# A change to a kernel

A Trainium2 kernel in raw Bass. Each change is traced through the code before it is run; then its result is given, and at the end why.

## The inputs

The reference program's inputs, by name, type and shape:

~~~text
x: float32 [2, 2048, 512]
cond_1024: float32 [2, 512]
L0_cond_weight: float32 [512, 512]
L0_attn_w_qkv: float32 [512, 1536]
L0_attn_w_out: float32 [512, 512]
L0_cond2_Wx: float32 [512, 512]
L0_cond2_Wh: float32 [512, 512]
L0_cond2_b: float32 [512]
L0_ffn_W1: float32 [512, 2048]
L0_ffn_b1: float32 [2048]
L0_ffn_W2: float32 [2048, 512]
L0_ffn_b2: float32 [512]
~~~

## The kernel

This version passes the check below. Parts that the changes do not touch are left out, as marked.

~~~python
from contextlib import ExitStack
import concourse.bass as bass
from concourse import mybir
P = 128
F32 = mybir.dt.float32
F32R = mybir.dt.float32r
I32 = mybir.dt.int32
I8 = mybir.dt.int8
ALU = mybir.AluOpType
ACT = mybir.ActivationFunctionType
AX_X = mybir.AxisListType.X
NEG_INF = -1e30
EPS = 1e-8
STATE_TOLERANCE = 2.0 ** -17
KB = 1024
SPLIT = ("xT", "x1T", "cT", "q", "k", "oT")
SBUF_FROM, SBUF_TO = 16512, 229344
class Item:
    def __init__(self, name):
        self.name, self.use, self.split = name, None, None
        self.kind, self.w = name.rstrip("_")[:-1], int(name.rstrip("_")[-1])
class Plan:
# ... lines 23 to 25 left out
        self.last = False
        use, split = use0, split0
        for s, row in enumerate(self.slots):
# ... lines 29 to 35 left out
def block_kernel(nc, x, cond, w_cond, w_qkv, w_out, w_x, w_h, b_h, w1, b1, w2, b2, out):
    B, L, D = x.shape
    DC = D // P
    HEAD = 32
    GH = P // HEAD
    WIN = P
    TT = 2 * WIN
    BLK = TT // WIN
    NT = B * L // TT
    TPB = NT // B
    RUN = 32
    COLS = B * L // RUN
    CPB = COLS // B
    CPT = TT // RUN
    MAX_SWEEPS = CPB + 1
    F = w1.shape[1]
    FC = F // P
    TS = 4
    NF = RUN // TS
    HR = 4
    assert COLS == P and D == 512 and WIN == P and TPB % 2 == 0
    SCALE = float(HEAD) ** -0.5
    COND_SCALE = float(D) ** -0.5
    UNITS = BLK * DC
    x_tiles = x.rearrange("b l d -> (b l) d").rearrange("(n q p) d -> n p q d", q=BLK, p=P)
    out_by_run = out.rearrange("b l d -> (b l) d").rearrange("(p t) d -> p t d", t=RUN)
    residual = nc.dram_tensor("residual", (B * L, D), F32, kind="Internal").ap()
    res_tiles = residual.rearrange("(n q p) d -> n p q d", q=BLK, p=P)
    res_by_run = residual.rearrange("(p t) d -> p t d", t=RUN)
    xp_dram = nc.dram_tensor("xp_dram", (NT, P, DC * TT), F32, kind="Internal").ap()
    h_dram = nc.dram_tensor("h_dram", (RUN, P, DC * COLS), F32, kind="Internal").ap()
    def put(name, shape, at, dt=F32):
        n = 4
        for d in shape[1:]:
            n *= d
        assert SBUF_FROM + at + n <= SBUF_TO, (name, at + n)
        return nc.alloc_sbuf_tensor_at(name, shape, dt, offset=SBUF_FROM + at), at + n
    def pair(name, shape, at):
        hi, at = put(name + "_hi", shape, at, F32R)
        lo, at = put(name + "_lo", shape, at, F32R)
        return (hi, lo), at
    R1, R2 = 0, 64 * KB
    w_cond_s, a = pair("w_cond", [P, DC, D], R1)
    w_qkv_s, a = pair("w_qkv", [P, DC, 3 * D], a)
    assert a == R2
    w_out_s, a = pair("w_out", [P, DC, D], R2)
    w_x_s, a = pair("w_x", [P, DC, D], a)
    x_nat = [None, None]
    x_nat[0], a = put("x_nat0", [P, BLK, D], a)
    x_nat[1], a = put("x_nat1", [P, BLK, D], a)
    x1_nat, a = put("x1_nat", [P, BLK, D], a)
    xT, a = pair("xT", [P, DC, TT], a)
    cT_at = a
    cT, a = pair("cT", [P, DC, TT], a)
    k_at = a
    kT, a = pair("kT", [P, DC, 4, P], a)
    v_nat, a = put("v_nat", [P, 4, D], a)
    q_one, a = pair("q_one", [P, GH, DC, TT], a)
    own_at = a
    own_T, prev_T, probs = [], [], []
    for group, name, n in ((own_T, "own_T", 2), (prev_T, "prev_T", 2), (probs, "probs", 4)):
        if group is probs:
            probs_at = a
        for i in range(n):
            t, a = put(f"{name}{i}", [P, GH, P], a)
            group.append(t)
    stage_k, stage_v, stage_own, stage_probs = (put(name, [P, DC, D], at)[0] for name, at in (
        ("stage_k", k_at), ("stage_v", k_at + 4 * DC * D), ("stage_own", own_at), ("stage_probs", probs_at)))
    oT, a = pair("oT", [P, DC, P], a)
    ident, a = put("ident", [P, P], a)
    own_mask, a = put("own_mask", [P, P], a)
    prev_mask, a = put("prev_mask", [P, P], a)
    xp_stage, a = put("xp_stage", [P, DC, TT], a)
    mix_end = a
    w_sq = (x1_nat, xp_stage)
# ... lines 111 to 167 left out
    with ExitStack() as ctx:
        def sem(name):
            return ctx.enter_context(nc.semaphore(name))
        ps = ctx.enter_context(nc.psum_tensor("ps", [P, 8, 512], F32))
# ... lines 172 to 175 left out
        w_in = [sem(f"w_in{i}") for i in range(6)]
# ... lines 177 to 181 left out
        setup_gps = sem("setup_gps")
# ... lines 183 to 189 left out
        split_hi = sem("split_hi")
# ... lines 191 to 226 left out
        relu_done = sem("relu_done")
        hid_hi = sem("hid_hi")
        hid_split = sem("hid_split")
        hid_used = sem("hid_used")
        y_full = sem("y_full")
        y_ready = sem("y_ready")
        res_back = sem("res_back")
        res_b2 = sem("res_b2")
        y_stored = [sem("y_stored0"), sem("y_stored1")]
        SET_IDENT, SET_Q, SET_ALL = 10, 12, 14
        parts = [(stage_probs, w_cond, w_cond_s, 0), (stage_k, w_qkv, w_qkv_s, D), (stage_own, w_qkv, w_qkv_s, 0),
                 (stage_v, w_qkv, w_qkv_s, 2 * D), (stage_probs, w_out, w_out_s, 0), (stage_own, w_x, w_x_s, 0)]
        parts = [(src[:, :, :], w.rearrange("(c p) n -> p c n", p=P)[:, :, at:at + D],
                  [t[:, :, at:at + D] for t in dst]) for src, w, dst, at in parts]
        STAGED_AFTER = {4: 1, 5: 3}
        WEIGHTS = len(parts)
        LAG_T, LAG_V = 4, 5
        CREDIT = 4
        SLOTS = UNITS + LAG_V
        FL = 2
        H_AT = 12
        MID = [["v1_", "x1T0", "x1T1"], [], ["xp0"], ["xp1"], ["xT0", "xT1"], ["cT0"], ["cT1"], ["k0"],
               ["oT0", "k1"], ["q0"], ["q1"], ["out0"], ["oT1", "v0", "out1"]]
        FIRST = [["xT0", "xT1"], ["cT0"], ["cT1"], [], ["k0"], ["k1"], [], [],
                 ["oT0", "q0"], ["q1"], [], ["out0"], ["oT1", "v0", "out1"]]
        ENDING = [["v1_", "x1T0", "x1T1"], [], ["xp0"], [], [], ["xp1"], [], [],
                  ["oT0"], ["out0"], [], [], ["oT1", "out1"], ["x1T0_", "x1T1_"], ["xp0_", "xp1_"]]
        BEFORE = [["xT0", "xT1"], ["cT0", "cT1"], ["k0", "k1"], ["q0", "q1"], ["v0", "v1"]]
        TURNS = ("xT", "x1T")
        before = Plan(BEFORE, 0, 0, 0, 0)
        first = Plan(FIRST, 0, 0, before.uses, before.splits)
        mid = Plan(MID, 0, 0, 0, 0)
        USE0 = before.uses + first.uses - mid.uses
        SPLIT0 = before.splits + first.splits - mid.splits
        assert mid.uses % 2 == 0 and len(MID) == len(FIRST) == SLOTS
        def plan_of(n, kind):
            if kind == "first":
                return first
            plan = Plan(ENDING if kind == "last" else MID, n * (mid.uses // 2), n * mid.splits, USE0, SPLIT0)
            plan.last = kind == "last"
            return plan
        def steps_before(n, half):
            return n * 2 * UNITS + half * (DC + 1)
        def emptied(eng, plan, name):
            use = plan.items[name].use
            eng.wait_ge(work_empty[use % 2], 1 + plan.rounds + use // 2 + 1)
        def last_emptied(eng, plan):
            use = plan.use0 - 1
            eng.wait_ge(work_empty[use % 2], 1 + plan.rounds + use // 2 + 1)
        def all_tiles(eng, tile):
            tile(0, 0, "first", 0)
            with eng.Fori(0, (NT - 2) // 2) as it:
                tile(it * 2 + 1, 1, "mid", it + 1)
                tile(it * 2 + 2, 0, "mid", it + 1)
            tile(NT - 1, 1, "last", NT // 2)
        def scores_of(par, u):
            all_s = score_bank[u % 2].rearrange("p b (h k) -> p (b h) k", h=2)
            first, second = all_s[:, :, 0:P], all_s[:, :, P:2 * P]
            return (all_s, second, first) if par == 0 and u < DC else (all_s, first, second)
        LAST = plan_of(NT - 1, "last")
        block = ctx.enter_context(nc.Block())
        @block.sync
        def _(sp):
# ... lines 290 to 292 left out
                sp.sem_inc(h_out[j], 16)
            for i in range(2):
                sp.sem_inc(y_stored[i], 16)
            sp.dma_start(x_nat[0][:, :, :], x_tiles[0]).then_inc(x_in[0], 16)
            for i in range(4):
                sp.dma_start(parts[i][0], parts[i][1]).then_inc(w_in[i], 16)
            sp.dma_start(x_nat[1][:, :, :], x_tiles[1]).then_inc(x_in[1], 16)
            for i in range(4, WEIGHTS):
                sp.wait_ge(w_lo, STAGED_AFTER[i])
                sp.dma_start(parts[i][0], parts[i][1]).then_inc(w_in[i], 16)
            def store_xp(plan, name, n):
                emptied(sp, plan, name)
                sp.dma_start(xp_dram[bass.ds(n, 1)].rearrange("n p f -> (n p) f"),
                             xp_stage[:, :, :].rearrange("p c t -> p (c t)")).then_inc(xp_out, 16)
            def tile(n, par, kind, load):
                plan = plan_of(n, kind)
                if kind == "mid":
                    store_xp(plan, "xp1", n - 1)
                emptied(sp, plan, "out1")
                sp.dma_start(res_tiles[bass.ds(n, 1)].rearrange("n p q d -> (n p) q d"), x1_nat[:, :, :])\
                    .then_inc(res_out, 16)
                if load:
                    sp.dma_start(x_nat[par][:, :, :], x_tiles[bass.ds(n + 2, 1)].rearrange("n p q d -> (n p) q d"))\
                        .then_inc(x_in[par], 16)
            tile(0, 0, "first", True)
            with sp.Fori(0, (NT - 4) // 2) as it:
                tile(it * 2 + 1, 1, "mid", True)
                tile(it * 2 + 2, 0, "mid", True)
            tile(NT - 3, 1, "mid", True)
            tile(NT - 2, 0, "mid", False)
            sp.wait_ge(work_full, LAST.first_use + LAST.items["v1_"].use + 1)
            def load_xp(n):
                sp.dma_start(xp[:, :, n * CPT:(n + 1) * CPT, :],
                             xp_dram[n].rearrange("p (c n t) -> p c n t", c=DC, t=RUN)).then_inc(xp_in, 16)
            sp.dma_start(w_h_sb[:, :, :], w_h.rearrange("(c p) n -> p c n", p=P)).then_inc(w_h_in, 16)
            sp.wait_ge(xp_out, 16 + 16 * (NT - 2))
            for n in range(NT - 2):
                load_xp(n)
            tile(NT - 1, 1, "last", False)
            sp.wait_ge(res_out, 16 + 16 * NT)
            def load_h(n, signal):
                sp.dma_start(h_in_sb[:, :, :, :].rearrange("p t c n -> p t (c n)"),
                             h_dram[bass.ds(n * TS, TS)].rearrange("t p f -> p t f")).then_inc(signal, 16)
# ... lines 336 to 339 left out
            with sp.While(lambda: sp.snap(again)):
                s = sp.snap(sweep, min_val=0, max_val=MAX_SWEEPS)
                def store_states(tr):
                    for j in range(HR):
                        t = tr * HR + j
                        sp.wait_ge(h_done, DC + (s * RUN + t + 1) * DC)
                        sp.dma_start(h_dram[bass.ds(t, 1)].rearrange("t p f -> (t p) f"),
                                     states[:, j, :, :].rearrange("p c n -> p (c n)")).then_inc(h_out[j], 16)
                EARLY = 5
# ... lines 349 to 360 left out
            sp.wait_ge(scan_over, 1)
            def ffn_tile(n, first, last):
                if first:
                    sp.wait_ge(w2_lo, FC)
                sp.wait_ge(y_ready, 1 + n * TS)
                sp.dma_start(res_in[:, :, :], res_by_run[:, bass.ds(n * TS, TS), :]).then_inc(res_back, 16)
                if not last:
                    sp.wait_ge(h_lo, n + 1)
                    load_h(n + 1, h_in)
                for q in range(TS):
                    sp.wait_ge(y_ready, 1 + n * TS + q + 1)
                    sp.dma_start(out_by_run[:, bass.ds(n * TS + q, 1), :].rearrange("p t d -> p (t d)"), y_out[q % 2][:, :])\
                        .then_inc(y_stored[q % 2], 16)
            ffn_tile(0, True, False)
            with sp.Fori(0, (NF - 2) // 2) as it:
                ffn_tile(it * 2 + 1, False, False)
                ffn_tile(it * 2 + 2, False, False)
            ffn_tile(NF - 1, False, True)
            for i in range(2):
                sp.wait_ge(y_stored[i], 16 + 16 * NF * TS // 2)
        @block.gpsimd
        def _(gp):
            nc.gpsimd.memset(ident[:, :], 0.0).then_inc(setup_gps, 1)
            nc.gpsimd.memset(own_mask[:, :], 1.0).then_inc(setup_gps, 1)
            nc.gpsimd.memset(prev_mask[:, :], 1.0).then_inc(setup_gps, 1)
            nc.gpsimd.memset(own_pred[:, :], 1).then_inc(setup_gps, 1)
            nc.gpsimd.memset(ones[:, :], 1.0).then_inc(setup_gps, 1)
            nc.gpsimd.memset(v_nat[:, 3, :], 0.0).then_inc(setup_gps, 1)
            gp.wait_ge(setup_gps, 6)
            nc.gpsimd.affine_select(out=ident[:, :], in_=ident[:, :], compare_op=ALU.not_equal, fill=1.0,
                                    base=0, pattern=[[-1, P]], channel_multiplier=1).then_inc(setup_gps, 1)
            nc.gpsimd.affine_select(out=own_mask[:, :], in_=own_mask[:, :], compare_op=ALU.is_ge, fill=0.0,
                                    base=0, pattern=[[1, P]], channel_multiplier=-1).then_inc(setup_gps, 1)
            nc.gpsimd.affine_select(out=prev_mask[:, :], in_=prev_mask[:, :], compare_op=ALU.is_ge, fill=0.0,
                                    base=-1, pattern=[[-1, P]], channel_multiplier=1).then_inc(setup_gps, 1)
            nc.gpsimd.affine_select(out=own_pred[:, :], in_=own_pred[:, :], compare_op=ALU.is_ge, fill=0,
                                    base=0, pattern=[[-1, P]], channel_multiplier=1).then_inc(setup_gps, 1)
            for t in q_one:
                nc.gpsimd.memset(t[:, :, :, :].bitcast(F32), 0.0).then_inc(setup_gps, 1)
            gp.wait_ge(w_lo, 4)
            for t in kT:
                nc.gpsimd.memset(t[:, :, 3, :].bitcast(F32), 0.0).then_inc(setup_gps, 1)
            def tile(n, par, kind, half):
                for u in range(UNITS):
                    gp.wait_ge(inv_ready, n * UNITS + u + 1)
                    nc.gpsimd.tensor_tensor(probs[u % 4][:, :, :], probs[u % 4][:, :, :],
                                            row_inv[:, u % 4, :].unsqueeze(2).to_broadcast([P, GH, P]),
                                            ALU.mult).then_inc(norm_done, 1)
            all_tiles(gp, tile)
# ... lines 410 to 417 left out
            for k in range(DC):
                gp.wait_ge(w1_in[k % 2], 16 * (k // 2 + 1))
                nc.gpsimd.tensor_copy(w1_s[0][:, k, :], w1_stage[k % 2][:, :]).then_inc(w1_hi, 1)
                gp.wait_ge(w1_hi, k + 1)
                nc.gpsimd.tensor_tensor(w1_s[1][:, k, :], w1_stage[k % 2][:, :], w1_s[0][:, k, :].bitcast(F32),
                                        ALU.subtract).then_inc(w1_lo, 1)
                if k + 2 < DC:
                    gp.wait_ge(w1_lo, k + 1)
                    gp.dma_start(w1_stage[k % 2][:, :], w1[(k + 2) * P:(k + 3) * P, :]).then_inc(w1_in[k % 2], 16)
            for m in range(FC):
                gp.wait_ge(w2_hi, m + 1)
                nc.gpsimd.tensor_tensor(w2_s[1][:, m, :], w2_stage[m][:, :], w2_s[0][:, m, :].bitcast(F32),
                                        ALU.subtract).then_inc(w2_lo, 1)
            gp.wait_ge(b2_in, 16)
            with gp.Fori(0, NF) as n:
                gp.wait_ge(res_back, (n + 1) * 16)
                nc.gpsimd.tensor_tensor(res_in[:, :, :], res_in[:, :, :],
                                        b2_rows[:, :].unsqueeze(1).to_broadcast([P, TS, D]), ALU.add).then_inc(res_b2, 1)
        @block.scalar
        def _(act):
            for b in range(B):
                act.dma_start(cond_T[:, :, b], cond[b].rearrange("(c p) -> p c", p=P),
                              allow_slow_non_contiguous=True).then_inc(cond_in, 16)
            act.dma_start(bh_T[:, :], b_h.rearrange("(c p) -> p c", p=P), allow_slow_non_contiguous=True).then_inc(biases_in, 16)
            act.dma_start(b1_T[:, :], b1.rearrange("(c p) -> p c", p=P), allow_slow_non_contiguous=True).then_inc(biases_in, 16)
            act.nop().then_inc(exp_done, CREDIT)
            act.nop().then_inc(h_done, DC)
            act.nop().then_inc(relu_done, 4)
            def w_part(i):
                act.wait_ge(w_in[i], 16)
                nc.scalar.activation(parts[i][2][0], parts[i][0], ACT.Copy).then_inc(w_hi, 1)
            w_part(0)
            act.wait_ge(setup_dve, 3)
            nc.scalar.activation(demod[:, :, :], ys[:, :, :], ACT.Sqrt).then_inc(setup_act, 1)
            def full(plan, item):
                act.wait_ge(work_full, plan.first_use + item.use + 1)
            def emit(plan, item, n, par):
                name, w = item.kind, item.w
                if name == "oT":
                    act.wait_ge(pv_done, CREDIT + n * UNITS + (w + 1) * DC)
                    nc.scalar.activation(oT[0][:, :, :], o_bank, ACT.Copy).then_inc(split_hi, 1)
                    return
                if name == "out":
                    return
                full(plan, item)
                bank = work_bank[item.use % 2]
                if name == "xT":
                    for j in range(2):
                        last = nc.scalar.activation(xT[0][:, 2 * w + j, :], bank[:, j * TT:(j + 1) * TT], ACT.Copy,
                                                    scale=ys_now[:, 2 * w + j:2 * w + j + 1])
                    last.then_inc(split_hi, 1)
                elif name == "cT":
                    for j in range(2):
                        last = nc.scalar.activation(cT[0][:, 2 * w + j, :], bank[:, j * TT:(j + 1) * TT], ACT.Copy,
                                                    scale=demod_now[:, 2 * w + j:2 * w + j + 1])
                    last.then_inc(split_hi, 1)
                elif name == "x1T":
                    nc.scalar.activation(xT[0][:, 2 * w:2 * w + 2, :], bank.rearrange("p (c t) -> p c t", c=2),
                                         ACT.Copy).then_inc(split_hi, 1)
                elif name == "q":
                    for r in range(GH):
                        rows = slice(r * HEAD, (r + 1) * HEAD)
                        last = nc.scalar.activation(q_one[0][rows, r, 2 * w:2 * w + 2, :],
                                                    bank[rows, :].rearrange("p (g t) -> p g t", g=2), ACT.Copy)
                    last.then_inc(split_hi, 1)
                elif name == "k":
                    nc.scalar.activation(kT[0][:, 2 * w:2 * w + 2, 2 * par:2 * par + 2, :],
                                         bank.rearrange("p (g s t) -> p g s t", g=2, s=2), ACT.Copy)\
                        .then_inc(split_hi, 1)
                elif name == "v":
                    nc.scalar.activation(v_nat[:, 2 * par + w, :], bank, ACT.Copy).then_inc(work_empty[item.use % 2], 1)
                elif name == "xp":
                    if w == 0 and not plan.last:
                        act.wait_ge(xp_out, 16 * n)
                    for j in range(2):
                        c = 2 * w + j
                        if plan.last:
                            k = NT - 1 if item.name[-1] == "_" else NT - 2
                            dst = xp[:, c, k * CPT:(k + 1) * CPT, :].rearrange("p n t -> p (n t)")
                        else:
                            dst = xp_stage[:, c, :]
                        last = nc.scalar.activation(dst, bank[:, j * TT:(j + 1) * TT], ACT.Identity,
                                                    bias=bh_T[:, c:c + 1])
                    last.then_inc(work_empty[item.use % 2], 1)
            act.wait_ge(now_set, 1)
            act.wait_ge(biases_in, 32)
            for i, row in enumerate(before.slots):
                if i == 2:
                    for part in (1, 2, 3):
                        w_part(part)
                    act.wait_ge(w_lo, 4)
                if i == 3:
                    act.wait_ge(setup_gps, SET_Q)
                for item in row:
                    emit(before, item, 0, 0)
            w_part(4)
            w_part(5)
            act.wait_ge(setup_gps, SET_ALL)
            def tile(n, par, kind, half):
                plan = plan_of(n, kind)
                for s in range(len(plan.slots)):
                    row = plan.slots[s]
                    if kind != "last" and s == plan.items["xT0"].slot:
                        act.wait_ge(now_set, n + 2)
                    if row and row[0].name[:2] == "oT":
                        emit(plan, row[0], n, par)
                        row = row[1:]
                    if s > 0 or kind == "first":
                        for item in row:
                            if item.kind in TURNS:
                                emit(plan, item, n, 1 - par)
                        row = [item for item in row if item.kind not in TURNS]
                    if s < UNITS:
                        U = n * UNITS + s
                        act.wait_ge(max_ready, U + 1)
                        act.wait_ge(turn_done, CREDIT + U + 1 - 4)
                        for r in range(GH):
                            last = nc.scalar.activation(
                                probs[s % 4][:, r, :], scores_of(par, s)[1][:, r, :], ACT.Exp,
                                bias=neg_max[:, s % 4, r:r + 1], scale=SCALE, accum_out=row_sum[:, s % 4, r:r + 1])
                        last.then_inc(exp_done, 1)
                    for item in row:
                        emit(plan, item, n, par if item.name == "v1_" else 1 - par)
            all_tiles(act, tile)
            act.wait_ge(flag_ready, 1)
# ... lines 543 to 545 left out
            with act.While(lambda: act.snap(again)):
                s = act.snap(sweep, min_val=0, max_val=MAX_SWEEPS)
                with act.Fori(0, RUN // HR) as tr:
                    for j in range(HR):
                        G = s * RUN + tr * HR + j
# ... lines 551 to 557 left out
            act.wait_ge(scan_over, 1)
            def h_part(n, par, first=False):
                if not first:
                    act.wait_ge(h_in, n * 16)
                nc.scalar.activation(h_s[par][0][:, :, :, :].rearrange("p t c n -> p (t c n)"),
                                     h_in_sb[:, :, :, :].rearrange("p t c n -> p (t c n)"), ACT.Copy).then_inc(h_hi, 1)
            def ffn_tile(n, par, first, last):
                for m in range(FC):
                    if first and m < FC // 2:
                        if m == 0:
                            act.wait_ge(w2_in, 16 * FC)
                        for c in (2 * m, 2 * m + 1):
                            nc.scalar.activation(w2_s[0][:, c, :], w2_stage[c][:, :], ACT.Copy).then_inc(w2_hi, 1)
                    act.wait_ge(hid_full, n * FC + m + 1)
                    act.wait_ge(hid_split, 2 + n * FC + m - 1)
# ... lines 573 to 585 left out
        def _(dve):
            step = [0]
            def then(ins):
                step[0] += 1
                ins.then_inc(setup_dve, 1)
                dve.wait_ge(setup_dve, step[0])
# ... lines 592 to 600 left out
            nc.vector.memset(before_tile[:, :], 0.0)
            dve.wait_ge(w_in[0], 16)
            for i, sq in enumerate(w_sq):
                half = stage_probs[:, 2 * i:2 * i + 2, :].rearrange("p a b -> p (a b)")
# ... lines 605 to 609 left out
            def w_rest(i):
                dve.wait_ge(w_hi, i + 1)
                nc.vector.tensor_tensor(parts[i][2][1], parts[i][0], parts[i][2][0].bitcast(F32),
                                        ALU.subtract).then_inc(w_lo, 1)
            w_rest(0)
            dve.wait_ge(setup_pe, 1)
# ... lines 616 to 626 left out
            def lo_part(plan, item, n, par):
                name, w = item.kind, item.w
                if name == "out":
                    dve.wait_ge(work_full, plan.first_use + item.use + 1)
                    if w == 0:
                        dve.wait_ge(res_out, 16 + n * 16)
                    nc.vector.tensor_tensor(x1_nat[:, w, :], work_bank[item.use % 2], x_nat[par][:, w, :], ALU.add)\
                        .then_inc(work_empty[item.use % 2], 1)
                    return
                if item.split is None:
                    return
                dve.wait_ge(split_hi, plan.first_split + item.split + 1)
                if name == "oT":
                    nc.vector.tensor_tensor(oT[1][:, :, :], o_bank, oT[0][:, :, :].bitcast(F32), ALU.subtract)\
                        .then_inc(o_ready, 1)
                    return
                bank = work_bank[item.use % 2]
                if name == "x1T":
                    last = nc.vector.tensor_tensor(xT[1][:, 2 * w:2 * w + 2, :], bank.rearrange("p (c t) -> p c t", c=2),
                                                   xT[0][:, 2 * w:2 * w + 2, :].bitcast(F32), ALU.subtract)
                elif name == "q":
                    for r in range(GH):
                        rows = slice(r * HEAD, (r + 1) * HEAD)
                        last = nc.vector.tensor_tensor(q_one[1][rows, r, 2 * w:2 * w + 2, :],
                                                       bank[rows, :].rearrange("p (g t) -> p g t", g=2),
                                                       q_one[0][rows, r, 2 * w:2 * w + 2, :].bitcast(F32), ALU.subtract)
                elif name == "k":
                    last = nc.vector.tensor_tensor(kT[1][:, 2 * w:2 * w + 2, 2 * par:2 * par + 2, :],
                                                   bank.rearrange("p (g s t) -> p g s t", g=2, s=2),
                                                   kT[0][:, 2 * w:2 * w + 2, 2 * par:2 * par + 2, :].bitcast(F32),
                                                   ALU.subtract)
                else:
                    dst, factor = (xT, ys_now) if name == "xT" else (cT, demod_now)
                    for j in range(2):
                        c = 2 * w + j
                        last = nc.vector.scalar_tensor_tensor(
                            out=dst[1][:, c, :], in0=bank[:, j * TT:(j + 1) * TT], scalar=factor[:, c:c + 1],
                            in1=dst[0][:, c, :].bitcast(F32), op0=ALU.mult, op1=ALU.subtract)
                last.then_inc(work_empty[item.use % 2], 1)
            for i, row in enumerate(before.slots):
                if i == 2:
                    for part in (1, 2, 3):
                        w_rest(part)
                if i == 3:
                    dve.wait_ge(setup_gps, SET_Q)
                for item in row:
                    lo_part(before, item, 0, 0)
            w_rest(4)
            w_rest(5)
            dve.wait_ge(setup_gps, SET_ALL)
            def tile(n, par, kind, half):
                plan = plan_of(n, kind)
                count = [0]
                def own(ins):
                    count[0] += 1
                    ins.then_inc(dve_step, 1)
                    dve.wait_ge(dve_step, steps_before(n, half) + count[0])
                if par == 0:
                    own(nc.vector.tensor_copy(before_now[:, :], before_tile[:, bass.ds(half, 1)]))
                def max_of(u):
                    dve.wait_ge(scores_done, n * UNITS + u + 1)
                    _, prev, own_s = scores_of(par, u)
                    if par == 0 and u < DC:
                        own(nc.vector.tensor_scalar(prev, prev, before_now[:, 0:1], None, ALU.add))
                    dve.sem_inc(select_gate, 1)
                    own(nc.vector.copy_predicated(prev, own_pred[:, :].unsqueeze(1).to_broadcast([P, GH, P]), own_s))
                    own(nc.vector.reduce_max(row_max[:, u % 4, :], prev, AX_X))
                    nc.vector.tensor_scalar(neg_max[:, u % 4, :], row_max[:, u % 4, :], -SCALE, None, ALU.mult)\
                        .then_inc(max_ready, 1)
                def invert(u):
                    dve.wait_ge(exp_done, CREDIT + n * UNITS + u + 1)
                    nc.vector.reciprocal(row_inv[:, u % 4, :], row_sum[:, u % 4, :]).then_inc(inv_ready, 1)
                def mask(u):
                    dve.wait_ge(turn_done, CREDIT + n * UNITS + u + 1)
                    dve.wait_ge(pv_done, CREDIT + n * UNITS + u - 1)
                    nc.vector.tensor_tensor(own_T[u % 2][:, :, :], turn_bank,
                                            own_mask[:, :].unsqueeze(1).to_broadcast([P, GH, P]), ALU.mult)
                    nc.vector.tensor_tensor(prev_T[u % 2][:, :, :], turn_bank,
                                            prev_mask[:, :].unsqueeze(1).to_broadcast([P, GH, P]), ALU.mult)\
                        .then_inc(masked, 1)
                for s in range(len(plan.slots)):
# ... lines 708 to 741 left out
            with dve.While(lambda: dve.snap(again)):
                s = dve.snap(sweep, min_val=0, max_val=MAX_SWEEPS)
                with dve.Fori(0, RUN // HR) as tr:
                    for j in range(HR):
                        G = s * RUN + tr * HR + j
# ... lines 747 to 752 left out
                STEPS = B + 4
                ends = states[:, HR - 1, :, :]
                dve.wait_ge(h_done, DC + (s + 1) * RUN * DC)
                for b in range(B):
                    lo = b * CPB
                    nc.vector.tensor_tensor(drift[:, :, lo:lo + CPB - 1], ends[:, :, lo:lo + CPB - 1],
                                            starts[:, :, lo + 1:lo + CPB], ALU.subtract).then_inc(state_step, 1)
                dve.wait_ge(state_step, s * STEPS + B)
                for b in range(B):
# ... lines 762 to 782 left out
            def h_rest(n, par):
                dve.wait_ge(h_hi, n + 1)
                nc.vector.tensor_tensor(h_s[par][1][:, :, :, :].rearrange("p t c n -> p (t c n)"),
                                        h_in_sb[:, :, :, :].rearrange("p t c n -> p (t c n)"),
                                        h_s[par][0][:, :, :, :].rearrange("p t c n -> p (t c n)").bitcast(F32),
                                        ALU.subtract).then_inc(h_lo, 1)
            def ffn_tile(n, par, last):
                for m in range(FC):
# ... lines 791 to 794 left out
                    nc.vector.tensor_tensor(hid_s[m % 4][1][:, :], hid_tmp[m % 2][:, :], hid_s[m % 4][0][:, :].bitcast(F32),
                                            ALU.subtract).then_inc(hid_split, 1)
                    if m == H_AT and not last:
                        h_rest(n + 1, 1 - par)
# ... lines 799 to 804 left out
            h_rest(0, 0)
            ffn_tile(0, 0, False)
            with dve.Fori(0, (NF - 2) // 2) as it:
                ffn_tile(it * 2 + 1, 1, False)
                ffn_tile(it * 2 + 2, 0, False)
            ffn_tile(NF - 1, 1, True)
        @block.tensor
        def _(pe):
            for j in range(2):
# ... lines 814 to 818 left out
            for m in range(DC):
                for k in range(DC):
                    sq = w_sq[k // 2][:, :, :].rearrange("p a b -> p (a b)")
                    at = (k % 2) * D + m * P
                    last = nc.tensor.matmul(ps[:, 0, m * B:(m + 1) * B], sq[:, at:at + P],
                                            ys_sq[:, k, :], start=(k == 0), stop=(k == DC - 1))
            last.then_inc(setup_pe, 1)
            pe.wait_ge(setup_dve, 3)
            pe.wait_ge(setup_gps, SET_IDENT)
            def three(dst, a, b, first, last):
                nc.tensor.matmul(dst, a[0], b[0], start=first, stop=False)
                nc.tensor.matmul(dst, a[0], b[1], start=False, stop=False)
                return nc.tensor.matmul(dst, a[1], b[0], start=False, stop=last)
            def turn(bank, src, w):
                for j in range(2):
                    for q in range(BLK):
                        c = 2 * w + j
                        last = nc.tensor.transpose(bank[:, j * TT + q * P:j * TT + (q + 1) * P],
                                                   src[:, q, c * P:(c + 1) * P], ident[:, :])
                return last
            def product(bank, weight, col, src, w):
                for j in range(2):
                    c = col + (2 * w + j) * P
                    for k in range(DC):
                        last = three(bank[:, j * TT:(j + 1) * TT], [p[:, k, c:c + P] for p in weight],
                                     [p[:, k, :] for p in src], k == 0, k == DC - 1)
                return last
            def rows(bank, src, q, weight, col):
                for k in range(DC):
                    last = three(bank, [p[:, k, q * P:(q + 1) * P] for p in src],
                                 [p[:, k, col:col + D] for p in weight], k == 0, k == DC - 1)
                return last
            def emit(plan, item, par, half):
                name, w, bank = item.kind, item.w, work_bank[item.use % 2]
                pe.wait_ge(work_empty[item.use % 2], 1 + plan.rounds + item.use // 2)
                if name == "xT":
                    if w == 0:
                        pe.wait_ge(x_in[par], 16 * (half + 1))
                    last = turn(bank, x_nat[par], w)
                elif name == "cT":
                    if w == 0:
                        emptied(pe, plan, "xT1")
                    last = product(bank, w_cond_s, 0, xT, w)
                elif name == "q":
                    last = product(bank, w_qkv_s, 0, cT, w)
                elif name == "k":
                    if w == 0:
                        emptied(pe, plan, "cT1")
                    last = product(bank, w_qkv_s, D, cT, w)
                elif name == "v":
                    last = rows(bank, cT, w, w_qkv_s, 2 * D)
                elif name == "out":
                    last = rows(bank, oT, 0, w_out_s, 0)
                elif name == "x1T":
                    if w == 0 and item.name == "x1T0_":
                        emptied(pe, plan, "out1")
                    elif w == 0:
                        last_emptied(pe, plan)
                    last = turn(bank, x1_nat, w)
                elif name == "xp":
                    if w == 0:
                        emptied(pe, plan, item.name.replace("xp0", "x1T1"))
                    last = product(bank, w_x_s, 0, xT, w)
                last.then_inc(work_full, 1)
            for row in before.slots:
# ... lines 884 to 889 left out
            def tile(n, par, kind, half):
                plan = plan_of(n, kind)
                def scores(u):
                    q, g = divmod(u, DC)
                    slot = 2 * par + q
                    if u == 0 and kind == "first":
                        pe.wait_ge(setup_gps, SET_ALL)
                    pe.wait_ge(exp_done, CREDIT + n * UNITS + u - 1)
                    both = slice(0, 4, 3) if slot == 0 else slice(slot - 1, slot + 1)
                    for r in range(GH):
                        last = three(scores_of(par, u)[0][:, r, :].rearrange("p (s k) -> p s k", s=2),
                                     [t[:, r, g, q * P:(q + 1) * P] for t in q_one], [t[:, g, both, :] for t in kT],
                                     True, True)
                    last.then_inc(scores_done, 1)
                def turn_probs(u):
                    pe.wait_ge(norm_done, n * UNITS + u + 1)
                    pe.wait_ge(masked, 1 + n * UNITS + u)
                    for r in range(GH):
                        last = nc.tensor.transpose(turn_bank[:, r, :], probs[u % 4][:, r, :], ident[:, :])
                    last.then_inc(turn_done, 1)
                def probs_v(u):
                    q, g = divmod(u, DC)
                    slot = 2 * par + q
                    if u == 0 and kind == "first":
                        last_emptied(pe, plan)
                    elif u == 0:
                        emptied(pe, plan, "v1_")
                    pe.wait_ge(masked, 1 + n * UNITS + u + 1)
                    if g == 0:
                        pe.wait_ge(o_ready, 1 + n * BLK + q)
                    for probs_T, s, first in ((prev_T, (slot - 1) % 4, True), (own_T, slot, False)):
                        for r in range(GH):
                            cols = slice(g * P + r * HEAD, g * P + (r + 1) * HEAD)
                            last = nc.tensor.matmul(o_bank[r * HEAD:(r + 1) * HEAD, g, :], v_nat[:, s, cols],
                                                    probs_T[u % 2][:, r, :], start=first, stop=not first,
                                                    tile_position=(0, r * HEAD))
                    last.then_inc(pv_done, 1)
                for s, row in enumerate(plan.slots):
                    if s < UNITS:
                        scores(s)
                    for item in row:
                        if item.kind in TURNS or item.name == "v1_":
# ... lines 932 to 936 left out
                    for item in row:
                        if item.kind == "oT" or item.kind in TURNS or item.name == "v1_":
                            continue
                        if item.kind == "out":
                            pe.wait_ge(o_ready, 1 + n * BLK + item.w + 1)
                            if kind == "first":
                                pe.wait_ge(w_lo, WEIGHTS)
                        emit(plan, item, 1 - par, half)
# ... lines 945 to 952 left out
            with pe.While(lambda: pe.snap(again)):
                s = pe.snap(sweep, min_val=0, max_val=MAX_SWEEPS)
                with pe.Fori(0, RUN // HR) as tr:
                    for j in range(HR):
                        G = s * RUN + tr * HR + j
# ... lines 958 to 966 left out
                pe.wait_ge(off_ready, s + 1)
                nc.tensor.matmul(ps[0:1, 0, 0:1], off[:, :], ones[:, :], start=True, stop=True).then_inc(count_ready, 1)
                pe.wait_ge(flag_ready, s + 2)
                pe.reg_add(sweep, sweep, 1)
                pe.reg_load(again, sweep_on[0:1, 0:1])
            pe.wait_ge(w1_lo, DC)
            def ffn_tile(n, par, first):
                for i in range(FC + FL):
                    if i < FC:
# ... lines 976 to 1005 left out
_INS = ["x", "cond_1024", "L0_cond_weight", "L0_attn_w_qkv", "L0_attn_w_out", "L0_cond2_Wx", "L0_cond2_Wh",
        "L0_cond2_b", "L0_ffn_W1", "L0_ffn_b1", "L0_ffn_W2", "L0_ffn_b2"]
def kernel(**inputs):
# ... lines 1009 to 1014 left out
    for name in _INS:
        a = _np.ascontiguousarray(inputs[name])
        arrays[f"in_{name}_dram"] = a
        args.append(nc.dram_tensor(f"in_{name}_dram", a.shape, _mybir.dt.from_np(a.dtype), kind="ExternalInput").ap())
    out = nc.dram_tensor("out_dram", inputs["x"].shape, _mybir.dt.float32, kind="ExternalOutput").ap()
# ... lines 1020 to 1023 left out
~~~

## The check

Each version is built for the chip and then run in the instruction-level simulator with its race detector on. The run must end, and the outputs must be finite and agree with the reference within bounds. A version can fail by a data race, a semaphore race, a deadlock, NaN or inf, wrong values, a read of memory that it has not written, or a refusal by the build. The simulator fills memory that was never written with NaN and refuses most reads of bytes that still belong to an earlier tile.

## Change 1, to the kernel above

~~~diff
--- before.py
+++ after.py
@@ -90,7 +90,7 @@
     k_at = a
     kT, a = pair("kT", [P, DC, 4, P], a)
     v_nat, a = put("v_nat", [P, 4, D], a)
-    q_one, a = pair("q_one", [P, GH, DC, TT], a)
+    qT, a = pair("qT", [P, DC, TT], a)
     own_at = a
     own_T, prev_T, probs = [], [], []
     for group, name, n in ((own_T, "own_T", 2), (prev_T, "prev_T", 2), (probs, "probs", 4)):
@@ -233,11 +233,12 @@
         res_back = sem("res_back")
         res_b2 = sem("res_b2")
         y_stored = [sem("y_stored0"), sem("y_stored1")]
-        SET_IDENT, SET_Q, SET_ALL = 10, 12, 14
+        SET_IDENT, SET_ALL = 10, 12
         parts = [(stage_probs, w_cond, w_cond_s, 0), (stage_k, w_qkv, w_qkv_s, D), (stage_own, w_qkv, w_qkv_s, 0),
                  (stage_v, w_qkv, w_qkv_s, 2 * D), (stage_probs, w_out, w_out_s, 0), (stage_own, w_x, w_x_s, 0)]
         parts = [(src[:, :, :], w.rearrange("(c p) n -> p c n", p=P)[:, :, at:at + D],
                   [t[:, :, at:at + D] for t in dst]) for src, w, dst, at in parts]
+        by_unit = w_out.rearrange("(r g d) n -> r d g n", g=DC, d=HEAD)
         STAGED_AFTER = {4: 1, 5: 3}
         WEIGHTS = len(parts)
         LAG_T, LAG_V = 4, 5
@@ -299,7 +300,11 @@
             sp.dma_start(x_nat[1][:, :, :], x_tiles[1]).then_inc(x_in[1], 16)
             for i in range(4, WEIGHTS):
                 sp.wait_ge(w_lo, STAGED_AFTER[i])
-                sp.dma_start(parts[i][0], parts[i][1]).then_inc(w_in[i], 16)
+                if i == 4:
+                    for r in range(GH):
+                        sp.dma_start(stage_probs[r * HEAD:(r + 1) * HEAD, :, :], by_unit[r]).then_inc(w_in[i], 16)
+                else:
+                    sp.dma_start(parts[i][0], parts[i][1]).then_inc(w_in[i], 16)
             def store_xp(plan, name, n):
                 emptied(sp, plan, name)
                 sp.dma_start(xp_dram[bass.ds(n, 1)].rearrange("n p f -> (n p) f"),
@@ -395,8 +400,6 @@
                                     base=-1, pattern=[[-1, P]], channel_multiplier=1).then_inc(setup_gps, 1)
             nc.gpsimd.affine_select(out=own_pred[:, :], in_=own_pred[:, :], compare_op=ALU.is_ge, fill=0,
                                     base=0, pattern=[[-1, P]], channel_multiplier=1).then_inc(setup_gps, 1)
-            for t in q_one:
-                nc.gpsimd.memset(t[:, :, :, :].bitcast(F32), 0.0).then_inc(setup_gps, 1)
             gp.wait_ge(w_lo, 4)
             for t in kT:
                 nc.gpsimd.memset(t[:, :, 3, :].bitcast(F32), 0.0).then_inc(setup_gps, 1)
@@ -444,7 +447,7 @@
             act.nop().then_inc(h_done, DC)
             act.nop().then_inc(relu_done, 4)
             def w_part(i):
-                act.wait_ge(w_in[i], 16)
+                act.wait_ge(w_in[i], 16 * (GH if i == 4 else 1))
                 nc.scalar.activation(parts[i][2][0], parts[i][0], ACT.Copy).then_inc(w_hi, 1)
             w_part(0)
             act.wait_ge(setup_dve, 3)
@@ -475,11 +478,8 @@
                     nc.scalar.activation(xT[0][:, 2 * w:2 * w + 2, :], bank.rearrange("p (c t) -> p c t", c=2),
                                          ACT.Copy).then_inc(split_hi, 1)
                 elif name == "q":
-                    for r in range(GH):
-                        rows = slice(r * HEAD, (r + 1) * HEAD)
-                        last = nc.scalar.activation(q_one[0][rows, r, 2 * w:2 * w + 2, :],
-                                                    bank[rows, :].rearrange("p (g t) -> p g t", g=2), ACT.Copy)
-                    last.then_inc(split_hi, 1)
+                    nc.scalar.activation(qT[0][:, 2 * w:2 * w + 2, :], bank.rearrange("p (c t) -> p c t", c=2),
+                                         ACT.Copy).then_inc(split_hi, 1)
                 elif name == "k":
                     nc.scalar.activation(kT[0][:, 2 * w:2 * w + 2, 2 * par:2 * par + 2, :],
                                          bank.rearrange("p (g s t) -> p g s t", g=2, s=2), ACT.Copy)\
@@ -506,8 +506,6 @@
                     for part in (1, 2, 3):
                         w_part(part)
                     act.wait_ge(w_lo, 4)
-                if i == 3:
-                    act.wait_ge(setup_gps, SET_Q)
                 for item in row:
                     emit(before, item, 0, 0)
             w_part(4)
@@ -645,11 +643,8 @@
                     last = nc.vector.tensor_tensor(xT[1][:, 2 * w:2 * w + 2, :], bank.rearrange("p (c t) -> p c t", c=2),
                                                    xT[0][:, 2 * w:2 * w + 2, :].bitcast(F32), ALU.subtract)
                 elif name == "q":
-                    for r in range(GH):
-                        rows = slice(r * HEAD, (r + 1) * HEAD)
-                        last = nc.vector.tensor_tensor(q_one[1][rows, r, 2 * w:2 * w + 2, :],
-                                                       bank[rows, :].rearrange("p (g t) -> p g t", g=2),
-                                                       q_one[0][rows, r, 2 * w:2 * w + 2, :].bitcast(F32), ALU.subtract)
+                    last = nc.vector.tensor_tensor(qT[1][:, 2 * w:2 * w + 2, :], bank.rearrange("p (c t) -> p c t", c=2),
+                                                   qT[0][:, 2 * w:2 * w + 2, :].bitcast(F32), ALU.subtract)
                 elif name == "k":
                     last = nc.vector.tensor_tensor(kT[1][:, 2 * w:2 * w + 2, 2 * par:2 * par + 2, :],
                                                    bank.rearrange("p (g s t) -> p g s t", g=2, s=2),
@@ -667,8 +662,6 @@
                 if i == 2:
                     for part in (1, 2, 3):
                         w_rest(part)
-                if i == 3:
-                    dve.wait_ge(setup_gps, SET_Q)
                 for item in row:
                     lo_part(before, item, 0, 0)
             w_rest(4)
@@ -825,10 +818,10 @@
             last.then_inc(setup_pe, 1)
             pe.wait_ge(setup_dve, 3)
             pe.wait_ge(setup_gps, SET_IDENT)
-            def three(dst, a, b, first, last):
-                nc.tensor.matmul(dst, a[0], b[0], start=first, stop=False)
-                nc.tensor.matmul(dst, a[0], b[1], start=False, stop=False)
-                return nc.tensor.matmul(dst, a[1], b[0], start=False, stop=last)
+            def three(dst, a, b, first, last, at=(0, 0)):
+                nc.tensor.matmul(dst, a[0], b[0], start=first, stop=False, tile_position=at)
+                nc.tensor.matmul(dst, a[0], b[1], start=False, stop=False, tile_position=at)
+                return nc.tensor.matmul(dst, a[1], b[0], start=False, stop=last, tile_position=at)
             def turn(bank, src, w):
                 for j in range(2):
                     for q in range(BLK):
@@ -896,10 +889,11 @@
                         pe.wait_ge(setup_gps, SET_ALL)
                     pe.wait_ge(exp_done, CREDIT + n * UNITS + u - 1)
                     both = slice(0, 4, 3) if slot == 0 else slice(slot - 1, slot + 1)
+                    rows = slice(g * HEAD, (g + 1) * HEAD)
                     for r in range(GH):
                         last = three(scores_of(par, u)[0][:, r, :].rearrange("p (s k) -> p s k", s=2),
-                                     [t[:, r, g, q * P:(q + 1) * P] for t in q_one], [t[:, g, both, :] for t in kT],
-                                     True, True)
+                                     [t[rows, r, q * P:(q + 1) * P] for t in qT], [t[rows, r, both, :] for t in kT],
+                                     True, True, (g * HEAD, 0))
                     last.then_inc(scores_done, 1)
                 def turn_probs(u):
                     pe.wait_ge(norm_done, n * UNITS + u + 1)
@@ -919,7 +913,7 @@
                         pe.wait_ge(o_ready, 1 + n * BLK + q)
                     for probs_T, s, first in ((prev_T, (slot - 1) % 4, True), (own_T, slot, False)):
                         for r in range(GH):
-                            cols = slice(g * P + r * HEAD, g * P + (r + 1) * HEAD)
+                            cols = slice(r * P + g * HEAD, r * P + (g + 1) * HEAD)
                             last = nc.tensor.matmul(o_bank[r * HEAD:(r + 1) * HEAD, g, :], v_nat[:, s, cols],
                                                     probs_T[u % 2][:, r, :], start=first, stop=not first,
                                                     tile_position=(0, r * HEAD))
~~~

### Trace

**Step 1. Hunks in order.**
1. `q_one` pair [P, GH, DC, TT] becomes `qT` pair [P, DC, TT]; `own_at` and the mixer tensors placed after it move down.
2. `SET_Q` goes, `SET_ALL` 14 → 12; new DRAM view `by_unit` of `w_out`.
3. SP: part 4 becomes four DMAs into 32-partition strips of `stage_probs`, all on `w_in[4]`.
4. GpSimd: two `q_one` memsets and their `setup_gps` increments go.
5. ScalarE: `w_part(4)` waits for 64.
6. ScalarE "q": one Copy from `work_bank` into `qT[0]`.
7. ScalarE: `SET_Q` wait removed.
8. VectorE "q": one subtract into `qT[1]`.
9. VectorE: `SET_Q` wait removed.
10. `three` gains `tile_position=at`.
11. `scores`: 32-row operands at tile `(g * HEAD, 0)` into `score_bank`.
12. `probs_v`: `cols` swaps r and g.

Constants: D = 512, DC = 4, GH = 4, HEAD = 32, TT = 256, BLK = 2, UNITS = 8.

**Step 2. SBUF layout.** `q_one` took 2 × 4·4·256·4 = 32 KiB per partition; `qT` takes 2 × 4·256·4 = 8 KiB. The mixer region shrinks by 24 KiB.

Does a staging alias now overlap `qT`? `kT` pair is 2 × 8 KiB and `v_nat` 8 KiB. `stage_k` lies at `k_at` (8 KiB, `kT` hi) and `stage_v` at `k_at + 8192` (`kT` lo). `qT` starts at `k_at + 24 KiB`. `stage_own` and `stage_probs` start at `own_at` and `probs_at`, both taken from `a` after `qT`. Neither reaches `qT`.

The later-phase tensors (`xp`, `w_h_sb`, FFN buffers) are placed in lines 111 to 167, which are left out; what they alias after the shift cannot be traced.

**Step 3. `setup_gps`.** Six memsets give 6, four `affine_select` give 10 = `SET_IDENT`. Before the change, two `q_one` memsets gave 12 and two `kT` memsets 14. Now the two `kT` memsets give 12 = `SET_ALL`. The waiters `act.wait_ge(setup_gps, SET_ALL)`, the VectorE one and the one in `scores` need every increment, 12 of 12.

What did the removed `SET_Q` waits guard? They ordered "q" writes after the zero fill, which is gone. They also implied the masks were built; `mask` and `copy_predicated` run in `tile`, after `dve.wait_ge(setup_gps, SET_ALL)`. No printed use of `SET_Q` or `q_one` remains.

The `kT[:, :, 3, :]` memsets still follow `gp.wait_ge(w_lo, 4)`, unchanged.

**Step 4. The split `w_out` load.** `"(r g d) n -> r d g n"` with g = 4, d = 32 gives r = 512/128 = 4. `by_unit[r]` is [32, 4, 512], the shape of `stage_probs[r*32:(r+1)*32, :, :]`. The last dim is contiguous, both sides are fp32, and the SBUF side takes partitions from dim 0.

Four DMAs share `w_in[4]`. The Trainium skill, "DMA: Bandwidth & Descriptors", warns that a partial count on a shared semaphore can be filled by another DMA's early completions. The only printed waiter is `act.wait_ge(w_in[i], 16 * (GH if i == 4 else 1))` = 64, the full total. `w_rest(4)` reads `stage_probs` after `w_hi >= 5`, hence after that wait.

Overwrite of part 0 in `stage_probs`: all four DMAs follow `sp.wait_ge(w_lo, 1)`. The four strips are disjoint and cover partitions 0–127, so nothing unwritten is read.

**Step 5. Writers of `qT`.** The ScalarE line has the form of "x1T": [P, 2, 256] from a 512-column bank. w = 0 writes chunks 0–1 and w = 1 chunks 2–3. There is one `split_hi` increment and one `work_empty` increment per item (`last.then_inc`), as before. Every byte of both halves is written after q0 and q1, so no zero fill is needed. The subtract has one PSUM input and one SBUF input, both starting at partition 0.

**Step 6. Do new reads meet new writes?** Before, unit u = (q, g) read only chunk g of Q and K. Now each unit reads all chunks r = 0..3, so both w halves matter for every unit.

Write after read, Q: in MID and FIRST, q0 sits in slot 9 or 8 and q1 in slot 10 or 9. `scores(s)` runs for s < 8. The "q" Copy waits on `work_full` from matmuls issued after `scores(7)`. The Trainium skill, "TensorE: Matmul & The Clock Gate", states that matmuls start and end in program order, so the score reads are finished.

K: k0 in slot 7 of MID writes slots `2*(1-par)`, `2*(1-par)+1` of chunks 0–1. For par = 0 that is slots 2–3; units 0–3 read slots 0 and 3, units 4–7 read slots 0–1. For par = 1 it writes slots 0–1; units 0–3 read 1–2, units 4–7 read 2–3. In FIRST k0 is in slot 4 and k1 in slot 5, both after `scores(3)`, the last reader of slot 3. No unit from 4 on touches the written slots.

Read after write: does `scores(0)` of the next tile see q1 and k1 finished? In MID the uses alternate banks, and `emit` waits `work_empty` for the item two uses back. Order: k0, k1, q0, q1, out0, v0, out1. out0 waits for q0, and v0 waits for q1, both on TensorE in the same tile. In FIRST the order q0, q1, out0, v0, out1 is the same. In BEFORE, v0 waits for q0 and v1 for q1. Use numbering is in `Plan.__init__`, partly left out. By the printed waits all chunks are complete before unit 0.

**Step 7. Score matmuls.** `qT[rows, r, q*P:(q+1)*P]` is [32, 128] and `kT[rows, r, both, :]` is [32, 2, 128]. Both start at partition 32g, matching `tile_position=(g * HEAD, 0)`; g = 3 gives 96, which the same skill page lists as a legal position. The output has 128 partitions from 0, column 0.

Bank conflict between row tiles? The Trainium skill, "PSUM — Partial Sum Buffer", says different row tiles must not write one bank at once. Within a unit all twelve matmuls use row tile g. Unit u+1 uses row tile g+1 but `score_bank[(u+1) % 2]`. Unit u+2 reuses the banks after `exp_done >= CREDIT + n*UNITS + u + 1`, the Exp of unit u, which follows `scores_done`. Neighbouring full-height matmuls write work, turn and o banks; the bank map is left out.

Accumulation: each `three` opens with `start=True` and closes before the next r begins, so cleared bits affect only finished data. The default `(0, 0)` fits every other caller, whose operands start at partition 0.

**Step 8. Head mapping.** Unit g, index r now handles feature columns r·128 + g·32 + d: r = 1, g = 2 gives 192–223. `cols` gives `128 + 64 = 192` to 224, in agreement; r = 3, g = 3 gives 480–511. The output lands in `o_bank[r*32 + d, g]`. `rows(bank, oT, 0, w_out_s, 0)` pairs chunk k = g, partition r·32 + d with `w_out_s` at the same place, which holds row r·128 + g·32 + d by step 4. The contraction over 32 rows equals the earlier one over 128 rows with 96 zeros.

**Step 9. Weighing.** No printed line yields a fault. The open points are the shifted aliases in lines left out and the PSUM bank map. The riskiest new access is the row-tiled score matmul, closed by `score_bank[u % 2]` with `pe.wait_ge(exp_done, CREDIT + n * UNITS + u - 1)`. The forecast is a pass.

Verdict before the run: it passes the check (chance of passing: 70 in 100).

### Result

The version passed the check.

## Why change 1 passed

A near version failed with a data race:

~~~text
PsumBankConflict: PSUM bank conflict (core 0): PE WRITE(ps) and the earlier PE WRITE(ps) both use PSUM bank 2, partitions 0-31, and nothing orders them: the earlier instruction is PE instruction #195 and engine PE is only synchronized with PE instructions through #168. PSUM collision: two Tensor Engine matmuls from different row tiles (stationary operands at SBUF partitions 0 and 32, tiling mode 32x128) write the same PSUM bank quadrant (partitions 0-127 and 0-127) without ordering. The PE array runs different row tiles of one tiling mode concurrently; on trn2 this is NRT error 1004 (PSUM_COLLISION) at 4 or more fp32 columns per matmul and silently wrong sums at 1-2 columns.
[cut]
~~~

From that version to this one (the hunks that bear on the fault; 4 others are left out):

~~~diff
--- before.py
+++ after.py
@@ -885,9 +890,9 @@
                     pe.wait_ge(exp_done, CREDIT + n * UNITS + u - 1)
                     both = slice(0, 4, 3) if slot == 0 else slice(slot - 1, slot + 1)
+                    rows = slice(g * HEAD, (g + 1) * HEAD)
                     for r in range(GH):
-                        rows = slice(r * HEAD, (r + 1) * HEAD)
                         last = three(scores_of(par, u)[0][:, r, :].rearrange("p (s k) -> p s k", s=2),
-                                     [t[rows, g, q * P:(q + 1) * P] for t in qT], [t[rows, g, both, :] for t in kT],
-                                     True, True, (r * HEAD, 0))
+                                     [t[rows, r, q * P:(q + 1) * P] for t in qT], [t[rows, r, both, :] for t in kT],
+                                     True, True, (g * HEAD, 0))
                     last.then_inc(scores_done, 1)
                 def turn_probs(u):
~~~

The riskiest place was the new row-tiled score matmul. The deciding rule comes from the Trainium skill, "PSUM — Partial Sum Buffer": TensorE writes from different row tiles of one tiling mode must not reach one bank × quadrant unordered. The message says the same, including error 1004 at 4 or more fp32 columns.

`scores_of` packs two heads per bank (`"p b (h k) -> p (b h) k", h=2`), 256 columns each, so r = 0 and r = 1 share a bank. The near version set `rows = slice(r * HEAD, (r + 1) * HEAD)` inside the r loop with tile `(r * HEAD, 0)`. Consecutive `three` calls then used stationary operands at partitions 0 and 32 with no wait between them. That fits the message's partitions 0 and 32 on bank 2, likely r = 0 and r = 1 of one unit.

This version takes `rows = slice(g * HEAD, (g + 1) * HEAD)` and `(g * HEAD, 0)`, so all twelve matmuls of a unit use one row tile. The next unit changes tile but writes `score_bank[u % 2]`'s other entry. Unit u + 2 returns to the banks only after its own `pe.wait_ge(exp_done, CREDIT + n * UNITS + u - 1)`, where the line's `u` is the later unit; it waits for the Exp of the unit two before, which follows that unit's `scores_done` through `max_ready`.

The original kernel had the same alternation and wait but no row tiles to order: zero-padded `q_one` gave full 128-row matmuls. A chip run is not shown.

The trace in hindsight. Step 7 decided it: one row tile per unit, alternate banks, and the `exp_done` wait.

Step 9 named the bank alternation and the wait as the closing lines but omitted the one the near version lacked, the row tile chosen by g.

Left-out lines carried four points: the shifted aliases (step 2), the use numbering (step 6), and in step 7 the bank map and "fits every other caller", which the printed code shows only for `product` and `rows`. The pass settles these for the simulator: no race, unwritten read or refusal arose from them.

To carry over. When a change replaces full-height matmuls with 32-row tiles, list the row tile and PSUM bank of each consecutive matmul. Within one tiling mode, a write from another row tile must go to another bank or quadrant than every unordered earlier one, or come after a wait that follows the earlier matmul's completion or an explicit drain.
